# A change to a kernel

A Trainium2 kernel in raw Bass. Each change is traced through the code before it is run; then its result is given, and at the end why.

## The inputs

The reference program's inputs, by name, type and shape:

~~~text
x: float32 [64, 32, 256]
cond_2048: float32 [64, 256]
L0_cond_ada_w: float32 [256, 1536]
L0_cond_ada_b: float32 [1536]
L0_cond_qkv_w: float32 [256, 6144]
L0_cond_qkv_b: float32 [6144]
L0_cond_out_w: float32 [2048, 256]
L0_cond_out_b: float32 [256]
L0_cond_ffn_w1: float32 [256, 1024]
L0_cond_ffn_b1: float32 [1024]
L0_cond_ffn_w2: float32 [1024, 256]
L0_cond_ffn_b2: float32 [256]
L1_cond_W_ih: float32 [256, 768]
L1_cond_W_hh: float32 [256, 768]
L1_cond_b_ih: float32 [768]
L1_cond_b_hh: float32 [768]
L2_cond_rms_weight: float32 [256]
L2_cond_Wk: float32 [256, 256]
L2_cond_Wo: float32 [256, 256]
L2_cond_ln_gamma: float32 [256]
L2_cond_ln_beta: float32 [256]
L3_cond_coupling: float32 [256, 256]
L3_cond_bias: float32 [256]
~~~

## The kernel

This version passes the check below. Parts that the changes do not touch are left out, as marked.

~~~python
import numpy as np
import concourse.bass as bass
from concourse import mybir
F32 = mybir.dt.float32
F32R = mybir.dt.float32r
BF16 = mybir.dt.bfloat16
ACT = mybir.ActivationFunctionType
ALU = mybir.AluOpType
AX = mybir.AxisListType
P = 128
B, T, D = 64, 32, 256
KC = D // P
TOK = B * T
NG = 4
GT = TOK // NG
GB = B // NG
# ... lines 17 to 24 left out
NBLK, BLK = 8, T // 8
# ... lines 26 to 48 left out
SHIFT1, SCALE1, GATE1, SHIFT2, SCALE2, GATE2 = range(6)
SOFT = ("max", "sub", "sum", "recip", "norm", "tr0", "tr1", "tr2", "tr3")
GATE = ("gate0", "add0", "gate1", "add1")
# ... lines 52 to 75 left out
def build(nc, xT, cond, ada_w, qkv_w, out_w, ffn_w1, ffn_w2, w_ih, w_hh, wk, wo, coup, vecs, out):
# ... lines 77 to 91 left out
    with ctx:
        x_all, ada, vec, cnd, ones, eps_t, gb, idle, perm = row(
            base, ("x_all", [P, KC, TOK], F32), ("ada", [P, 12, B], F32), ("vec", [P, NVEC], F32),
            ("cnd", [P, KC, B], F32), ("ones", [P, P], F32),
            ("eps_t", [P, 8], F32), ("gb", [P, 8], F32), ("idle", [P, P], BF16))
        W_hi, W_lo, a_w = row(perm, ("W_hi", [P, NU, KC, 3, HU * DH], F32R), ("W_lo", [P, NU, KC, 3, HU * DH], F32R))
        (wo_hi, wo_lo, stage, rs, x_hi0, x_lo0, x_hi1, x_lo1, qk, V, Pr, BD, o_hi, o_lo, mx, sm, a_end) = row(
            a_w, ("wo_hi", [P, HEADS, D], F32R), ("wo_lo", [P, HEADS, D], F32R), ("stage", [P, 3, HU * DH], F32),
            ("rs", [P, GT], F32),
# ... lines 101 to 108 left out
        x_hi, x_lo, xc, sq = (x_hi0, x_hi1), (x_lo0, x_lo1), (xc0, xc1), (sq0, sq1)
        q_off = perm + 2 * 48 * KB + 32 * KB + 6 * KB + 4 * KB * 2 + 2 * KB + 8 * KB
        ada_sb, _ = place("ada_sb", [P, KC, 6 * D], F32, q_off)
        (f1_raw, f2_raw, f1_hi, f1_lo, f2_hi, f2_lo, m_hi, m_lo, g_hi, g_lo, f_w) = row(
            perm, ("f1_raw", [P, KC, MLP], F32), ("f2_raw", [P, MC, D], F32),
            ("f1_hi", [P, KC, MLP], F32R), ("f1_lo", [P, KC, MLP], F32R),
            ("f2_hi", [P, MC, D], F32R), ("f2_lo", [P, MC, D], F32R),
            ("m_hi", [P, KC, GT], F32R), ("m_lo", [P, KC, GT], F32R),
            ("g_hi", [P, MC, GT], F32R), ("g_lo", [P, MC, GT], F32R))
        assert f_w <= a_w
        (xtb, xtb_end) = row(a_w, ("xtb", [P, KC, T + 1, B], F32))
        (xorig, fc, fsq, frs, gel, ysc, ih_raw, hh, ih_hi, ih_lo, wk_sb, wo_sb, cp, blk, blk_part, f_end) = row(
            xtb_end, ("xorig", [P, KC, TOK], F32), ("fc", [P, KC, GT], F32),
            ("fsq", [P, KC, GT], F32), ("frs", [P, GT], F32), ("gel", [P, 2, GT], F32), ("ysc", [P, GT], F32),
            ("ih_raw", [P, KC, 3 * D], F32), ("hh", [P, KC, 3 * D], F32),
            ("ih_hi", [P, KC, 3 * D], F32R), ("ih_lo", [P, KC, 3 * D], F32R),
            ("wk_sb", [P, KC, D], F32), ("wo_sb", [P, KC, D], F32), ("cp", [P, KC, D], F32),
            ("blk", [P, KC, NBLK, B], F32), ("blk_part", [P, KC, B], F32))
        (gi, y_hi, y_lo, ht, ar, az, rg, zg, zcg, ng, zh, rn, pn, zn, g_end) = row(
            perm, ("gi", [P, 6, T, B], F32), ("y_hi", [P, KC, TOK], F32R), ("y_lo", [P, KC, TOK], F32R),
            ("ht", [P, 2, KC, B], F32), *[(n, [P, KC, B], F32) for n in (
                "ar", "az", "rg", "zg", "zcg", "ng", "zh", "rn", "pn", "zn")])
        (frs4, s_r2, s_sc, s_at, s_wb, l_end) = row(
            perm, ("frs4", [P, T, B], F32), ("s_r2", [P, NBLK * B], F32), ("s_sc", [P, NBLK, B], F32), ("s_at", [P, NBLK, B], F32),
            ("s_wb", [P, NBLK, B], F32))
        assert l_end <= perm + 48 * KB
        yt, yt2, _ = row(perm + 48 * KB, ("yt", [P, KC, T, B], F32), ("yt2", [P, KC, T, B], F32))
        (wqr, wo_c, wo_m, s_mx, s_rs, att, blk_old, s_end) = row(
            g_end, ("wqr", [P, KC, P], F32), ("wo_c", [P, KC, D], F32), ("wo_m", [P, KC], F32), ("s_mx", [P, 2, B], F32),
            ("s_rs", [P, NBLK * B], F32), ("att", [P, KC, B], F32), ("blk_old", [P, KC, B], F32))
        keys, keys2, k_end = row(xtb_end + 24 * KB, ("keys", [P, KC, NBLK * B], F32), ("keys2", [P, KC, NBLK * B], F32))
        assert g_end <= a_w and s_end <= a_w and k_end <= xtb_end + 32 * KB
        RKN = ("q", "qraw", "q2", "q3", "q4", "w", "w4", "Z2", "Z3", "Z4", "E1", "U3", "U4", "V3", "V4", "m", "b4", "P", "D0", "D1", "D2", "th0", "th1")
        rk = {}
        off = xtb_end
        for n in RKN:
            rk[n], off = place("rk_" + n, [P, KC, B], F32, off)
        cpc, ident, db, off = row(off, ("cpc", [P, KC, D], F32), ("ident", [P, P], F32), ("db", [P, 8], F32))
        assert off <= xtb_end + 24 * KB
        ps = ctx.enter_context(nc.psum_tensor("ps", [P, 8, 512], F32))
        PJ = (0, 1)
        SB = 2
        OB = (3, 4)
        YB = (5, 6)
        TB = 7
        RK_PSUM = (("t3", 0, 0), ("U2", 0, 1), ("s1", 0, 2), ("s2", 0, 3),
                   ("s3", 0, 2), ("s4", 0, 3), ("qsq", 1, 0), ("V5", 6, 0))
        for n, bank, slot in RK_PSUM:
            rk[n] = ps[:, bank, KC * B * slot:KC * B * (slot + 1)].rearrange("p (c b) -> p c b", b=B)
        RK_BANK = ((SB, OB[0]), (OB[1], YB[0]))
        R_BANK, Z_BANK, N_BANK = (SB, OB[0]), (OB[1], YB[0]), (YB[1], TB)
        MEAN_BANK, VAR_BANK = (*PJ, *YB), (*OB, *PJ)
        def sem(name):
            return ctx.enter_context(nc.semaphore(name))
        ld_x, ld_x0, ld_v, ld_ada = sem("ld_x"), sem("ld_x0"), sem("ld_v"), sem("ld_ada")
        ld_w = [sem(f"ld_w{i}") for i in range(2)]
        ld_ffn = [sem(f"ld_ffn{i}") for i in range(2)]
        ld_stage, ld_late = sem("ld_stage"), sem("ld_late")
        consts, ada_mm, ada_dn, w_hi0, w_rdy, pool_w, wo_rdy = (sem(n) for n in (
            "consts", "ada_mm", "ada_dn", "w_hi0", "w_rdy", "pool_w", "wo_rdy"))
        ln_pe, ln_dve, ln_act, ln_pool, x1_hi, x1_lo = (sem(n) for n in (
# ... lines 170 to 175 stand in the diff
            "l2_pe", "l2_dve", "l2_act", "l2_pool", "m_hi_s", "m_lo_s", "fw_hi", "fw_lo"))
        up_done, gel_done, glo_done, down_done, fgate, ffn_out = (sem(n) for n in (
            "up_done", "gel_done", "glo_done", "down_done", "fgate", "ffn_out"))
        iw_hi, iw_lo, y0_hi, y0_lo, y_part, y_split, gi_mm, gi_act = (sem(n) for n in (
            "iw_hi", "iw_lo", "y0_hi", "y0_lo", "y_part", "y_split", "gi_mm", "gi_act"))
        h0, gru_pe, gru_act, gru_dve, gru_out = (sem(n) for n in ("h0", "gru_pe", "gru_act", "gru_dve", "gru_out"))
        p_pe, p_dve, p_act, p_keys, p_mean, p_cen, p_y, p_sq, p_var, p_dev, p_norm, p_beta, p_fin, blk_done, blk7 = (
            sem(n) for n in ("p_pe", "p_dve", "p_act", "p_keys", "p_mean", "p_cen", "p_y", "p_sq", "p_var", "p_dev",
                             "p_norm", "p_beta", "p_fin", "blk_done", "blk7"))
        rk_pe, rk_act, rk_dve, rk_pool, rk0, db_done, id_ones, id_done, stored = (sem(n) for n in (
            "rk_pe", "rk_act", "rk_dve", "rk_pool", "rk0", "db_done", "id_ones", "id_done", "stored"))
        def col(name, i):
            return vec[:, VEC[name] + i:VEC[name] + i + 1]
        def ada_rows(which, g, c=None):
            lo = 2 * which
            bs = bass.ds(g * GB, GB) if not isinstance(g, int) else slice(g * GB, g * GB + GB)
            if c is not None:
                return ada[:, lo + c, bs].unsqueeze(2).to_broadcast([P, GB, T])
            return ada[:, lo:lo + 2, bs].unsqueeze(3).to_broadcast([P, KC, GB, T])
        def group(tile, g, c=None):
            ts = bass.ds(g * GT, GT) if not isinstance(g, int) else slice(g * GT, g * GT + GT)
            return tile[:, :, ts] if c is None else tile[:, c, ts]
        def by_batch(ap):
            return ap.rearrange("p (b t) -> p b t", t=T)
        def quarter(tile, j, c=None):
            rows = tile[:, :, 8 * j:8 * j + 8, :]
            return rows.rearrange("p c t b -> p c (t b)") if c is None else rows[:, c].rearrange("p t b -> p (t b)")
        def by_row(tile, j):
            return tile[:, 8 * j:8 * j + 8, :].rearrange("p t b -> p (t b)").unsqueeze(1).to_broadcast([P, KC, GT])
        counts_from_one = {"pe": (pv_done, out_done, down_done),
                           "act": (gel_done,),
                           "dve": (olo_done, gate_done, glo_done, fgate, rk_dve),
                           "pool": (ffn_out,)}
        def start_counts(engine, name):
            for s in counts_from_one[name]:
                engine.sem_inc(s, RK_START - 2 if s is rk_dve else 1)
        block = ctx.enter_context(nc.Block())
        @block.sync
        def _(sp):
            sp.dma_start(vec[:, :], vecs).then_inc(ld_v, 16)
            sp.dma_start(cnd[:, :, :], cond).then_inc(ld_v, 16)
            sp.dma_start(x_all[:, :, 0:GT], xT[:, :, 0:GT]).then_inc(ld_x0, 16)
            sp.dma_start(ada_sb[:, :, :], ada_w).then_inc(ld_ada, 16)
            sp.dma_start(BD[:, 0:12, :].rearrange("p a b -> p (a b)"), qkv_w[0, :, 0, :]).then_inc(ld_w[0], 16)
            sp.dma_start(stage[:, :, :].rearrange("p a b -> p (a b)"), qkv_w[0, :, 1, :]).then_inc(ld_w[1], 16)
            sp.dma_start(x_all[:, :, GT:TOK], xT[:, :, GT:TOK]).then_inc(ld_x, 16)
            n = 0
            for u in range(1, NU + 1):
                for kc in range(KC if u < NU else 0):
                    if n == 0:
                        sp.wait_ge(w_rdy, 2)
                    else:
                        sp.wait_ge(pool_w, 2 * n)
                    sp.dma_start(stage[:, :, :].rearrange("p a b -> p (a b)"),
                                 qkv_w[u, :, kc, :]).then_inc(ld_stage, 16)
                    n += 1
                sp.wait_ge(pool_w, 2 * n)
                sp.dma_start(stage[:, 0:2, :].rearrange("p a b -> p (a b)"),
                             out_w[:, HU * (u - 1) * D:HU * u * D]).then_inc(ld_stage, 16)
                n += 1
            sp.wait_ge(proj_done, 12 * NU * NG)
            sp.dma_start(f1_raw[:, :, :], ffn_w1).then_inc(ld_ffn[0], 16)
            sp.dma_start(f2_raw[:, :, :], ffn_w2).then_inc(ld_ffn[1], 16)
            sp.wait_ge(gate_done, 1 + len(GATE) * NG)
            sp.wait_ge(out_done, 1 + HEADS * NG)
            sp.dma_start(xorig[:, :, :], xT).then_inc(ld_late, 16)
            sp.dma_start(ih_raw[:, :, :], w_ih).then_inc(ld_late, 16)
            sp.dma_start(hh[:, :, :], w_hh).then_inc(ld_late, 16)
            sp.dma_start(wk_sb[:, :, :], wk).then_inc(ld_late, 16)
            sp.dma_start(wo_sb[:, :, :], wo).then_inc(ld_late, 16)
            sp.dma_start(cp[:, :, :], coup).then_inc(ld_late, 16)
            for i in range(4):
                sp.wait_ge(rk_pool, rk_pool_count(8 * (i + 1), "store") if i < 3 else len(RK_POOL) * T)
                sp.dma_start(out[:, :, 8 * i:8 * i + 8, :], xtb[:, :, 8 * i:8 * i + 8, :]).then_inc(stored, 16)
            sp.wait_ge(stored, 64)
        @block.tensor
        def _(pe):
            start_counts(pe, "pe")
            def three(out_, pairs, first=True, last=True):
                n = 3 * len(pairs)
                i = 0
                for lh, ll, rh, rl in pairs:
                    for lhsT, rhs in ((lh, rh), (ll, rh), (lh, rl)):
                        r = pe.matmul(out_, lhsT, rhs, start=first and i == 0, stop=last and i == n - 1)
                        i += 1
                return r
            def stat(src, s):
# ... lines 263 to 269 stand in the diff
                else:
# ... lines 271 to 276 stand in the diff
                kind, i = piece
                p = {"q": 2 * i, "k": 2 * i + 1, "v": 8 + i}[kind]
                if p == 0:
                    if u == 0:
                        pe.wait_ge(x1_lo, ng + 1)
                        pe.wait_ge(w_rdy, 2)
                    else:
                        pe.wait_ge(pool_w, 6 * u - 2)
                if p >= 2 or n:
                    pe.wait_ge(act_evac if p % 2 == 0 else dve_evac, 6 * n + p // 2)
                o = ps[:, PJ[p % 2], :]
                xh, xl = x_hi[ng % 2], x_lo[ng % 2]
                if kind == "v":
                    ts = slice(i * P, i * P + P)
                    r = three(o, [(xh[:, c, ts], xl[:, c, ts], W_hi[:, u, c, 2, :], W_lo[:, u, c, 2, :])
                                  for c in range(KC)])
                else:
                    t, hs = "qk".index(kind), slice(i * DH, i * DH + DH)
                    r = three(o, [(W_hi[:, u, c, t, hs], W_lo[:, u, c, t, hs], xh[:, c, :], xl[:, c, :])
                                  for c in range(KC)])
                r.then_inc(proj_done, 1)
            def scores(n, h):
                pe.wait_ge(act_evac, 6 * n + h + 1)
                pe.wait_ge(dve_evac, 6 * n + h + 1)
                if h == 0 and n:
                    pe.wait_ge(soft, len(SOFT) * (n - 1) + 2)
                for i in range(NT):
                    for j in range(BT):
                        t = slice(i * P + j * T, i * P + j * T + T)
                        r = pe.matmul(ps[j * T:j * T + T, SB, (i * HU + h) * T:(i * HU + h) * T + T],
                                      qk[:, 0, h % 2, t], qk[:, 1, h % 2, t], start=True, stop=True)
                r.then_inc(scores_done, 1)
            def pv(U, h):
                if h == 0:
                    pe.wait_ge(soft, len(SOFT) * (U + 1))
                    pe.wait_ge(act_evac, 6 * (U + 1))
                    pe.wait_ge(dve_evac, 6 * (U + 1))
                pe.wait_ge(olo_done, 1 + 4 * U + max(h - 1, 0))
                for i in range(NT):
                    r = pe.matmul(ps[:, OB[h % 2], i * P:i * P + P], V[:, i, h * DH:h * DH + DH],
                                  BD[:, i * HU + h, :], start=True, stop=True)
                r.then_inc(pv_done, 1)
            def head_sum(U, u, h, g):
                pe.wait_ge(olo_done, 1 + 4 * U + h + 1)
                if h == 0:
                    pe.wait_ge(pool_w, 6 * (u + 1) if u < 3 else 20)
                    if u == 0:
                        pe.wait_ge(gate_done, 1 + len(GATE) * g)
                k = HU * u + h
                for c in range(KC):
                    cs = slice(c * P, c * P + P)
                    r = three(ps[:, YB[c], :], [(wo_hi[:, k, cs], wo_lo[:, k, cs], o_hi[:, h % 2, :], o_lo[:, h % 2, :])],
                              first=k == 0, last=k == HEADS - 1)
                r.then_inc(out_done, 1)
            pe.wait_ge(consts, 1)
            ln_mean(0)
            pe.wait_ge(ld_v, 32)
            pe.wait_ge(ld_ada, 16)
            for j in range(12):
                for c in range(KC):
                    r = pe.matmul(ps[:, YB[j // 6], (j % 6) * B:(j % 6) * B + B], ada_sb[:, c, j * P:j * P + P],
                                  cnd[:, c, :], start=c == 0, stop=c == KC - 1)
            r.then_inc(ada_mm, 1)
            ln_var(0)
            FIRST = [("q", 0), ("k", 0), ("q", 1), ("k", 1), ("S", 0), ("q", 2), ("k", 2), ("S", 1), ("q", 3), ("k", 3),
                     ("S", 2), ("v", 0), ("S", 3), ("v", 1), ("v", 2), ("v", 3)]
            STEP = [("q", 0), ("k", 0), ("q", 1), ("k", 1), ("S", 0), ("q", 2), ("k", 2), ("S", 1), ("PV", 0), ("q", 3),
                    ("PV", 1), ("k", 3), ("Y", 0), ("S", 2), ("PV", 2), ("Y", 1), ("PV", 3), ("S", 3), ("v", 0),
                    ("Y", 2), ("v", 1), ("v", 2), ("v", 3), ("Y", 3)]
            def run(order, U, u, g, project):
                n = U + 1 if U is not None else 0
                ng = 0 if U is None else g if u < NU - 1 else g + 1
                un = (u + 1) % NU if U is not None else 0
                for kind, i in order:
                    if kind == "PV":
                        pv(U, i)
                    elif kind == "Y":
                        head_sum(U, u, i, g)
                    elif not project:
                        pass
                    elif kind == "S":
                        scores(n, i)
                    else:
                        proj(n, ng, un, (kind, i))
            run(FIRST, None, 0, 0, True)
            def l2_mean(g):
                pe.wait_ge(gate_done, 1 + len(GATE) * (g + 1))
                if not isinstance(g, int) or g:
# ... lines 365 to 374 stand in the diff
                    if not last and u == 0:
                        ln_mean(g + 1)
                    if not last and u == 1:
                        ln_var(g + 1)
                    if last and u == 1:
                        l2_mean(0)
                    if last and u == 2:
                        l2_var(0)
                    run(STEP, U, u, g, not (last and u == NU - 1))
            for g in range(NG):
                attention(g, g == NG - 1)
            def ffn(g, last):
                pe.wait_ge(m_lo_s, g + 1)
                for m in range(MC):
                    if not last and m == 0:
                        l2_mean(g + 1)
                    if not last and m == 4:
                        l2_var(g + 1)
                    pe.wait_ge(gel_done, 1 + 2 * (MC * g + max(m - 1, 0)))
                    ms = slice(m * P, m * P + P)
                    three(ps[:, PJ[m % 2], :], [(f1_hi[:, c, ms], f1_lo[:, c, ms], m_hi[:, c, :], m_lo[:, c, :])
                                                for c in range(KC)]).then_inc(up_done, 1)
                for c in range(KC):
                    pe.wait_ge(fgate, 1 + KC * g)
                    pe.wait_ge(gate_done, 1 + len(GATE) * NG)
                    pe.wait_ge(fw_lo, 2)
                    cs = slice(c * P, c * P + P)
                    for m in range(MC):
                        if c == 0:
                            pe.wait_ge(glo_done, 1 + MC * g + m + 1)
                        r = three(ps[:, YB[c], :], [(f2_hi[:, m, cs], f2_lo[:, m, cs], g_hi[:, m, :], g_lo[:, m, :])],
                                  first=m == 0, last=m == MC - 1)
                    r.then_inc(down_done, 1)
            pe.wait_ge(fw_lo, 1)
            with pe.Fori(0, NG - 1) as g:
                ffn(g, False)
            ffn(NG - 1, True)
            def keep_warm(n, bank=TB):
                for _ in range(n):
                    pe.matmul(ps[:, bank, 0:P], idle[:, :], idle[:, :], start=True, stop=True)
            def input_gates(j, lo, hi):
                for i in range(lo, hi):
                    m, c, term = i // 6, i % 6 // 3, i % 3
                    if i == 0:
                        pe.wait_ge(y0_lo if j == 0 else y_split, KC if j == 0 else 1 + 8 * (j - 1))
                    if i % 6 == 0 and 6 * j + m > 1:
                        pe.wait_ge(gi_act, 6 * j + m - 1)
                    ms, js = slice(m * P, m * P + P), slice(GT * j, GT * j + GT)
                    r = pe.matmul(ps[:, PJ[m % 2], :], (ih_hi if term != 1 else ih_lo)[:, c, ms],
                                  (y_hi if term != 2 else y_lo)[:, c, js], start=i % 6 == 0, stop=i % 6 == 5)
                    if i % 6 == 5:
                        r.then_inc(gi_mm, 1)
            def state_tile(t, part, c, k, bank, twice=True):
                ms = slice((KC * part + c) * P, (KC * part + c) * P + P)
                h_ = ht[:, t % 2, k, :]
                if twice:
                    return pe.matmul(ps[:, bank[c], 0:2 * B], hh[:, k, ms], h_.unsqueeze(1).to_broadcast([P, 2, B]),
                                     start=k == 0, stop=k == KC - 1)
                return pe.matmul(ps[:, bank[c], 0:B], hh[:, k, ms], h_, start=k == 0, stop=k == KC - 1)
            def mean_mm(j):
                pe.wait_ge(gru_out, 8 * (j + 1))
                for c in range(KC):
                    r = pe.matmul(ps[:, MEAN_BANK[j], :], ones[:, :], xtb[:, c, 8 * j:8 * j + 8, :].rearrange("p t b -> p (t b)"),
# ... lines 438 to 451 left out
            def rms_old():
                for k in range(KC):
                    r = pe.matmul(ps[:, PJ[1], 0:OLD * B], ones[:, :], keys2[:, k, 0:OLD * B], start=k == 0, stop=k == KC - 1)
                r.then_inc(p_pe, 1)
            def pool_ahead(t):
                if t == 24:
                    pe.wait_ge(gi_act, 6 * NG)
# ... lines 459 to 471 left out
            def recur(t):
# ... lines 473 to 486 left out
                if j < NG - 1:
# ... lines 488 to 502 left out
            def rms7():
                pe.wait_ge(p_act, at(0, POOL_ACT, "square7"))
                for k in range(KC):
                    r = pe.matmul(ps[:, OB[0], 0:B], ones[:, :], keys2[:, k, OLD * B:], start=k == 0, stop=k == KC - 1)
# ... lines 507 to 512 left out
            def att_out():
                pe.wait_ge(p_dve, at(0, POOL_DVE, "att1"))
                for c in range(KC):
                    for k in range(KC):
                        r = pe.matmul(ps[:, TB, c * B:c * B + B], wo_c[:, k, c * P:c * P + P], att[:, k, :],
# ... lines 518 to 526 left out
            for j in range(4):
                pe.wait_ge(p_sq, j + 1)
                for c in range(KC):
                    r = pe.matmul(ps[:, VAR_BANK[j], :], ones[:, :],
# ... lines 531 to 575 left out
        def _(act):
            start_counts(act, "act")
            def ln_square(g):
                act.wait_ge(ln_dve, 2 * g + 1)
                act.activation(sq[g % 2][:, :, :], xc[g % 2][:, :, :], ACT.Square).then_inc(ln_act, 1)
            def ln_sqrt(g):
                act.wait_ge(ln_pe, 2 * g + 2)
                if g:
                    act.wait_ge(ln_pool, 3 * g)
                act.activation(rs[:, :], ps[:, TB, :], ACT.Sqrt, bias=eps_t[:, 0:1]).then_inc(ln_act, 1)
            def high(g):
                act.wait_ge(ln_pool, 3 * g + 3)
                act.activation(x_hi[g % 2][:, :, :], xc[g % 2][:, :, :], ACT.Copy).then_inc(x1_hi, 1)
            def query(n, u, h):
                act.wait_ge(proj_done, 12 * n + 2 * h + 1)
# ... lines 591 to 596 left out
            def value(n, i):
                act.wait_ge(proj_done, 12 * n + 8 + i + 1)
# ... lines 599 to 612 left out
            for kc, src in enumerate((BD[:, 0:12, :].rearrange("p a b -> p (a b)"),
                                      stage[:, :, :].rearrange("p a b -> p (a b)"))):
                act.wait_ge(ld_w[kc], 16)
                act.activation(W_hi[:, 0, kc, :, :].rearrange("p a b -> p (a b)"), src, ACT.Copy).then_inc(w_hi0, 1)
# ... lines 617 to 622 left out
            def l2_square(g):
                act.wait_ge(l2_dve, 2 * g + 1)
                if not isinstance(g, int) or g:
                    act.wait_ge(l2_pe, 2 * g)
                first = isinstance(g, int) and g == 0
                act.activation((sq[0] if first else fsq)[:, :, :], (xc[0] if first else fc)[:, :, :], ACT.Square).then_inc(l2_act, 1)
            def l2_sqrt(g):
                act.wait_ge(l2_pe, 2 * g + 2)
                if not isinstance(g, int) or g:
                    act.wait_ge(l2_pool, 3 * g)
                act.activation((rs if isinstance(g, int) and g == 0 else frs)[:, :], ps[:, TB, :], ACT.Sqrt, bias=eps_t[:, 0:1]).then_inc(l2_act, 1)
            def m_high(g):
                act.wait_ge(l2_pool, 3 * g + 3)
                if not isinstance(g, int) or g:
                    act.wait_ge(up_done, MC * g)
                else:
                    act.wait_ge(proj_done, 12 * NU * NG)
                act.activation(m_hi[:, :, :], (xc[0] if isinstance(g, int) and g == 0 else fc)[:, :, :], ACT.Copy).then_inc(m_hi_s, 1)
# ... lines 641 to 671 left out
            for g in range(NG):
                attention(g, g == NG - 1)
# ... lines 674 to 692 left out
            with act.Fori(0, NG - 1) as g:
                ffn(g, False)
            ffn(NG - 1, True)
            act.wait_ge(ld_late, 96)
            act.activation(ih_hi[:, :, :], ih_raw[:, :, :], ACT.Copy).then_inc(iw_hi, 1)
            act.wait_ge(down_done, 1 + KC * NG)
            for c in range(KC):
                act.wait_ge(ffn_out, 1 + 4 * (NG - 1) + 2 * c + 2)
# ... lines 701 to 708 left out
            def recur(t):
# ... lines 710 to 721 left out
                if j < NG - 1:
# ... lines 723 to 750 left out
            def squares(j):
# ... lines 752 to 767 left out
            squares(0)
            squares(1)
            inverse_dev(0)
            squares(2)
            inverse_dev(1)
            squares(3)
# ... lines 774 to 782 left out
            for t in range(T):
                def dve_done(name, step=t):
                    act.wait_ge(rk_dve, RK_START + at(step, RK_DVE, name))
                def tanhs(k, src, step, names):
                    for c in range(KC):
                        if step >= 0:
                            dve_done(names[c], step)
                        act.activation(rk[f"th{k % 2}"][:, c, :], rk[src][:, c, :], ACT.Tanh).then_inc(rk_act, 1)
                def square(src, factor):
                    act.activation(rk["qsq"][:, :, :], rk[src][:, :, :], ACT.Square, scale=factor ** 0.5).then_inc(rk_act, 1)
# ... lines 793 to 809 left out
        def _(dve):
            start_counts(dve, "dve")
            dve.memset(idle[:, :], 0.0)
            dve.memset(ones[:, :], 1.0 / D)
            dve.memset(eps_t[:, :], LN_EPS).then_inc(consts, 1)
            def ln_center(g):
                dve.wait_ge(ln_pe, 2 * g + 1)
                if g > 1:
                    dve.wait_ge(proj_done, 48 * (g - 1))
                dve.tensor_tensor(xc[g % 2][:, :, :], group(x_all, g),
                                  ps[:, TB, :].unsqueeze(1).to_broadcast([P, KC, GT]), ALU.subtract).then_inc(ln_dve, 1)
            def ln_recip(g):
                dve.wait_ge(ln_act, 2 * g + 2)
                dve.reciprocal(rs[:, :], rs[:, :]).then_inc(ln_dve, 1)
            def low(g):
                dve.wait_ge(x1_hi, g + 1)
                dve.tensor_tensor(x_lo[g % 2][:, :, :], xc[g % 2][:, :, :], x_hi[g % 2][:, :, :].bitcast(F32), ALU.subtract).then_inc(x1_lo, 1)
            def key(n, u, h):
                dve.wait_ge(proj_done, 12 * n + 2 * h + 2)
                if h >= 2 or n:
                    dve.wait_ge(scores_done, 4 * n + h - 1)
                dve.tensor_scalar(qk[:, 1, h % 2, :], ps[:, PJ[1], :], col("qkv_b", HEADS + HU * u + h), None,
                                  ALU.add).then_inc(dve_evac, 1)
            def value(n, i):
                dve.wait_ge(proj_done, 12 * n + 8 + i + 1)
# ... lines 835 to 837 left out
            def out_low(U, u, h):
                dve.wait_ge(ohi_done, 4 * U + h + 1)
                dve.scalar_tensor_tensor(o_lo[:, h % 2, :], ps[:, OB[h % 2], :], col("qkv_b", 2 * HEADS + HU * u + h),
                                         o_hi[:, h % 2, :].bitcast(F32), ALU.add, ALU.subtract).then_inc(olo_done, 1)
# ... lines 842 to 845 left out
            def soft_a(U):
# ... lines 847 to 849 left out
                if U % NU == 1 and U > NU:
                    dve.wait_ge(gate_done, 1 + len(GATE) * (U // NU))
# ... lines 852 to 865 left out
            def l2_center(g):
                dve.wait_ge(l2_pe, 2 * g + 1)
                if not isinstance(g, int) or g:
                    dve.wait_ge(m_lo_s, g)
                else:
                    dve.wait_ge(proj_done, 12 * NU * (NG - 1))
                dve.tensor_tensor((xc[0] if isinstance(g, int) and g == 0 else fc)[:, :, :], group(x_all, g),
                                  ps[:, TB, :].unsqueeze(1).to_broadcast([P, KC, GT]), ALU.subtract).then_inc(l2_dve, 1)
            def l2_recip(g):
                dve.wait_ge(l2_act, 2 * g + 2)
                f = rs if isinstance(g, int) and g == 0 else frs
                dve.reciprocal(f[:, :], f[:, :]).then_inc(l2_dve, 1)
            def m_low(g):
                dve.wait_ge(m_hi_s, g + 1)
                dve.tensor_tensor(m_lo[:, :, :], (xc[0] if isinstance(g, int) and g == 0 else fc)[:, :, :], m_hi[:, :, :].bitcast(F32), ALU.subtract).then_inc(m_lo_s, 1)
            def gate(g):
                scratch = Pr[:, :, :].rearrange("p a s -> p (a s)")
                dve.wait_ge(out_done, 1 + 16 * g + 16)
                dve.wait_ge(soft, len(SOFT) * min(NU * g + NU + 1, NU * NG))
                for c in range(KC):
                    if c:
                        dve.wait_ge(gate_done, 1 + at(g, GATE, "add0"))
                    dve.scalar_tensor_tensor(by_batch(scratch), by_batch(ps[:, YB[c], :]), col("out_b", c),
                                             ada_rows(GATE1, g, c), ALU.add, ALU.mult).then_inc(gate_done, 1)
                    dve.wait_ge(gate_done, 1 + at(g, GATE, f"gate{c}"))
                    dve.tensor_tensor(group(x_all, g, c), group(x_all, g, c), scratch, ALU.add).then_inc(gate_done, 1)
# ... lines 892 to 894 left out
            for j in range(12):
                one = 1.0 if j // 2 in (SCALE1, SCALE2) else 0.0
                r = dve.tensor_scalar(ada[:, j, :], ps[:, YB[j // 6], (j % 6) * B:(j % 6) * B + B], col("ada_b", j), one,
                                      ALU.add, ALU.add)
            r.then_inc(ada_dn, 1)
            ln_recip(0)
            for kc, src in enumerate((BD[:, 0:12, :].rearrange("p a b -> p (a b)"),
                                      stage[:, :, :].rearrange("p a b -> p (a b)"))):
                dve.wait_ge(w_hi0, kc + 1)
                dve.tensor_tensor(W_lo[:, 0, kc, :, :].rearrange("p a b -> p (a b)"), src,
# ... lines 905 to 956 left out
            for g in range(NG):
                attention(g, g == NG - 1)
            def ffn(g, last):
# ... lines 960 to 969 left out
                for c in range(KC):
                    dve.wait_ge(down_done, 1 + KC * g + c + 1)
                    dve.wait_ge(ffn_out, 1 + 4 * g + 2 * c)
                    dve.scalar_tensor_tensor(by_batch(ysc[:, :]), by_batch(ps[:, YB[c], :]), col("ffn_b2", c),
                                             ada_rows(GATE2, g, c), ALU.add, ALU.mult).then_inc(fgate, 1)
            dve.wait_ge(fw_hi, 2)
            dve.tensor_tensor(f2_lo[:, :, :], f2_raw[:, :, :], f2_hi[:, :, :].bitcast(F32), ALU.subtract).then_inc(fw_lo, 1)
            with dve.Fori(0, NG - 1) as g:
                ffn(g, False)
            ffn(NG - 1, True)
            dve.wait_ge(iw_hi, 1)
            dve.tensor_tensor(ih_lo[:, :, :], ih_raw[:, :, :], ih_hi[:, :, :].bitcast(F32), ALU.subtract).then_inc(iw_lo, 1)
            dve.wait_ge(down_done, 1 + KC * NG)
            dve.wait_ge(glo_done, 1 + MC * NG)
# ... lines 984 to 988 left out
            dve.tensor_tensor(gb[:, 0:4], vec[:, VEC["b_ih"]:VEC["b_ih"] + 4], vec[:, VEC["b_hh"]:VEC["b_hh"] + 4], ALU.add)
# ... lines 990 to 1004 left out
            dve.wait_ge(ffn_out, 1 + 4 * NG)
            dve.tensor_scalar(db[:, 0:KC], vec[:, VEC["l3_bias"]:VEC["l3_bias"] + KC], C_, -C_ * SHIFT, ALU.mult,
                              ALU.add).then_inc(db_done, 1)
            dve.tensor_scalar(cpc[:, :, :], cp[:, :, :], C_, None, ALU.mult)
            dve.tensor_copy(rk["qraw"][:, :, :], cnd[:, :, :])
            dve.tensor_scalar(rk["P"][:, :, :], cnd[:, :, :], C_, -C_ * SHIFT, ALU.mult, ALU.add).then_inc(rk_dve, 1)
# ... lines 1011 to 1014 left out
            def recur(t):
# ... lines 1016 to 1024 left out
                def pre_r(c):
                    pe_(f"r{c}")
                    dve.tensor_tensor(ar[:, c, :], ps[:, R_BANK[c], 0:B], gate(0, c), ALU.add).then_inc(gru_dve, 1)
                def pre_z(c):
                    pe_(f"z{c}")
                    dve.tensor_tensor(az[:, c, :], ps[:, Z_BANK[c], 0:B], gate(1, c), ALU.add).then_inc(gru_dve, 1)
                def r_hn(c):
                    pe_(f"hn{c}")
                    act_(f"r{c}")
                    dve.scalar_tensor_tensor(rn[:, c, :], ps[:, N_BANK[c], 0:B], col("b_hh", 4 + c), rg[:, c, :],
                                             ALU.add, ALU.mult).then_inc(gru_dve, 1)
                def pre_n(c):
                    mine(f"r_hn{c}")
                    dve.tensor_tensor(pn[:, c, :], rn[:, c, :], gate(2, c), ALU.add).then_inc(gru_dve, 1)
# ... lines 1039 to 1044 left out
                def state(c):
# ... lines 1046 to 1048 left out
                    dve.tensor_tensor(new[:, c, :], zn[:, c, :], zh[:, c, :], ALU.add).then_inc(gru_dve, 1)
# ... lines 1050 to 1073 left out
            dve.tensor_tensor(blk[:, :, OLD, :], blk_old[:, :, :], ht[:, T % 2, :, :], ALU.add).then_inc(blk7, 1)
# ... lines 1075 to 1080 left out
            def scored(part, cols, score_ps, rms_ps):
# ... lines 1082 to 1084 left out
                act_done_(f"sq{part}")
                step(f"resid{part}", dve.scalar_tensor_tensor(resid[:, cols], rms_ps, LN_EPS, s_r2[:, cols], ALU.add, ALU.mult))
# ... lines 1087 to 1112 left out
            step("awo", dve.tensor_tensor(awo, ps[:, TB, 0:KC * B].rearrange("p (c b) -> p c b", b=B),
                                          s_mx[:, 0, :].unsqueeze(1).to_broadcast([P, KC, B]), ALU.mult))
            done("awo")
            def add_att(j):
                dve.wait_ge(p_cen, 2 * j + 2)
                for c in range(KC):
                    rows = yt[:, c, 8 * j:8 * j + 8, :]
                    r = dve.tensor_tensor(rows, rows, awo[:, c, :].unsqueeze(1).to_broadcast([P, 8, B]), ALU.add)
# ... lines 1121 to 1137 left out
            dve.tensor_tensor(quarter(xtb, 0), quarter(xtb, 0), quarter(yt, 0), ALU.add).then_inc(rk0, 1)
# ... lines 1139 to 1142 left out
            M, Ad, Su = ALU.mult, ALU.add, ALU.subtract
# ... lines 1144 to 1184 left out
                inc(dve.tensor_tensor(half("q3", 0), a2, half("w", 0), Su))
                inc(dve.tensor_tensor(half("q3", 1), coupling(2, 1), half("w", 1), Su))
                pool("b4")
                inc(STT(r_["s2"], r_["q2"], W2, r_["s1"], M, Ad))
                mine("q3b")
                inc(STT(r_["Z4"], r_["q3"], 2 * (1 - A_ * C_), r_["b4"], M, Ad))
                mine("s2")
                inc(STT(r_["s3"], r_["q3"], W3, r_["s2"], M, Ad))
                act_done("sq3")
                inc(STT(r_["w"], r_["qsq"], -2 * C_, r_["q3"], Ad, M))
                a3 = coupling(3, 0)
                mine("w3")
                inc(STT(half("q4", 0), a3, 2.0, half("w", 0), M, Su))
                inc(STT(half("q4", 1), coupling(3, 1), 2.0, half("w", 1), M, Su))
                mine("q4b")
                inc(STT(r_["s4"], r_["q4"], W4, r_["s3"], M, Ad))
                mine("s4")
                inc(dve.tensor_scalar(r_["P"], r_["s4"], C_ * (CLAMP - SHIFT), C_ * (-CLAMP - SHIFT), ALU.min, ALU.max))
                act_done("sq4")
                inc(STT(r_["w4"], r_["qsq"], -(C_ + 1) / 3, r_["q4"], Ad, M))
                mine("P")
                inc(dve.tensor_tensor(r_["E1"], r_[f"D{(t + 1) % 3}"], r_["P"], Su))
                a4 = coupling(4, 0)
                mine("w4")
                inc(STT(half("qraw", 0), a4, 1 / 3, half("w4", 0), M, Su))
                inc(STT(half("qraw", 1), coupling(4, 1), 1 / 3, half("w4", 1), M, Su))
            dve.wait_ge(rk_dve, RK_START + len(RK_DVE) * T)
            dve.tensor_scalar(r_["q"], r_["qraw"], CLAMP, -CLAMP, ALU.min, ALU.max).then_inc(rk_dve, 1)
        @block.gpsimd
        def _(pool):
            start_counts(pool, "pool")
            TT, TS = pool.tensor_tensor, pool.tensor_scalar
            def modulate(buf, factors, which_scale, which_shift, g, s_dve, s_pool):
                pool.wait_ge(s_dve, 2 * g + 2)
                TT(buf[:, :, :], buf[:, :, :], factors[:, :].unsqueeze(1).to_broadcast([P, KC, GT]), ALU.mult).then_inc(s_pool, 1)
                pool.wait_ge(s_pool, 3 * g + 1)
                b4 = buf[:, :, :].rearrange("p c (b t) -> p c b t", t=T)
                for i, (which, op) in enumerate(((which_scale, ALU.mult), (which_shift, ALU.add))):
                    for c in range(KC):
                        r = TT(b4[:, c], b4[:, c], ada_rows(which, g, c), op)
                    r.then_inc(s_pool, 1)
                    if i == 0:
                        pool.wait_ge(s_pool, 3 * g + 2)
            pool.wait_ge(ada_dn, 1)
            modulate(xc[0], rs, SCALE1, SHIFT1, 0, ln_dve, ln_pool)
            n = 0
            def split(hi, lo, src):
                nonlocal n
                pool.wait_ge(ld_stage, 16 * (n + 1))
                TS(hi, src, 1.0, 0.0, ALU.mult, ALU.add).then_inc(pool_w, 1)
                pool.wait_ge(pool_w, 2 * n + 1)
                TT(lo, src, hi.bitcast(F32), ALU.subtract).then_inc(pool_w, 1)
                n += 1
            flat = stage[:, :, :].rearrange("p a b -> p (a b)")
            for u in range(1, NU + 1):
                for kc in range(KC if u < NU else 0):
                    split(W_hi[:, u, kc, :, :].rearrange("p a b -> p (a b)"),
                          W_lo[:, u, kc, :, :].rearrange("p a b -> p (a b)"), flat)
# ... lines 1243 to 1250 stand in the diff
                    TT(ysc[:, :], ysc[:, :], group(x_all, g, c), ALU.add).then_inc(ffn_out, 1)
                    if c == 0:
                        pool.wait_ge(ld_late, 96)
                    pool.wait_ge(ffn_out, 1 + 4 * g + 2 * c + 1)
                    dst = xtb[:, c, 0:T, bass.ds(g * GB, GB)] if not isinstance(g, int) else xtb[:, c, 0:T, g * GB:g * GB + GB]
                    TT(dst.rearrange("p t b -> p b t"), by_batch(ysc[:, :]), by_batch(group(xorig, g, c)),
                       ALU.add).then_inc(ffn_out, 1)
            modulate(xc[0], rs, SCALE2, SHIFT2, 0, l2_dve, l2_pool)
            with pool.Fori(0, NG - 1) as g:
                modulate(fc, frs, SCALE2, SHIFT2, g + 1, l2_dve, l2_pool)
                finish(g)
            finish(NG - 1)
            def split_inputs(j):
                t8, at8 = slice(8 * j, 8 * j + 8), slice(GT * j, GT * j + GT)
                for c in range(KC):
                    r = pool.tensor_copy(y_hi[:, c, at8], xtb[:, c, t8, :].rearrange("p t b -> p (t b)"))
                r.then_inc(y_part, 1)
                pool.wait_ge(y_part, 1)
                TT(y_lo[:, :, at8], xtb[:, :, t8, :].rearrange("p c t b -> p c (t b)"), y_hi[:, :, at8].bitcast(F32),
                   ALU.subtract).then_inc(y_split, 1)
            def split_row(t):
                bs = slice(B * t, B * t + B)
                pool.tensor_copy(y_hi[:, :, bs], xtb[:, :, t, :]).then_inc(y_part, 1)
                pool.wait_ge(y_part, 1 + t - 2 * 8 + 1)
                TT(y_lo[:, :, bs], xtb[:, :, t, :], y_hi[:, :, bs].bitcast(F32), ALU.subtract).then_inc(y_split, 1)
            def keep_state(t):
                row_ = xtb[:, :, t, :]
                if t == T - 1:
                    pool.wait_ge(blk_done, 3 * NBLK - 1)
                    TT(blk_old[:, :, :], blk_part[:, :, :], row_, ALU.add).then_inc(blk_done, 1)
                    pool.wait_ge(blk_done, 3 * NBLK)
                pool.wait_ge(gru_dve, at(t, GRU_DVE, "h1"))
                TT(row_, row_, ht[:, (t + 1) % 2, :, :], ALU.add).then_inc(gru_out, 1)
                n, i = t // BLK, t % BLK
                if i and t < T - 1:
                    pool.wait_ge(gru_out, t + 1)
                    if i > 1:
                        pool.wait_ge(blk_done, (BLK - 1) * n + i - 1)
                    so_far = xtb[:, :, t - 1, :] if i == 1 else blk_part[:, :, :]
                    to = blk_part[:, :, :] if i < BLK - 1 else blk[:, :, n, :]
                    TT(to, so_far, row_, ALU.add).then_inc(blk_done, 1)
            pool.wait_ge(ffn_out, 1 + 4 * NG)
            pool.wait_ge(down_done, 1 + KC * NG)
            split_inputs(1)
            for t in range(T):
                keep_state(t)
                if t < 8 * (NG - 2):
                    split_row(t + 16)
            pool.memset(xtb[:, :, T, :], 0.0)
            r_ = {n: rk[n][:, :, :] for n in rk}
            pool.memset(r_["m"], 1.0).then_inc(id_ones, 1)
            pool.wait_ge(id_ones, 1)
            pool.affine_select(ident[:, :], rk["m"][:, :, :].rearrange("p c b -> p (c b)"), [[-1, P]], ALU.is_equal, 0.0, base=0,
                               channel_multiplier=1).then_inc(id_done, 1)
            for j in range(4):
                pool.wait_ge(p_cen, 2 * j + 2)
                for c in range(KC):
                    r = TS(quarter(xtb, j, c), quarter(xtb, j, c), col("ln_beta", c), None, ALU.add)
                r.then_inc(p_beta, 1)
            def add_in(j, c):
                pool.wait_ge(p_norm, j + 1)
                pool.wait_ge(p_beta, j + 1)
                return TT(quarter(xtb, j, c), quarter(xtb, j, c), quarter(yt, j, c), ALU.add)
# ... lines 1314 to 1316 left out
            TT(r_["U3"], r_["D0"], r_["V3"], ALU.subtract).then_inc(rk_pool, 1)
# ... lines 1318 to 1320 left out
            def keep(t):
# ... lines 1322 to 1324 left out
                TT(xtb[:, :, t, :], xtb[:, :, t, :], r_["q"], ALU.add).then_inc(rk_pool, 1)
            for t in range(T):
# ... lines 1327 to 1334 left out
                TT(r_["U4"], drow, r_["V4"], ALU.subtract).then_inc(rk_pool, 1)
                dve_("q2b")
                TT(r_["m"], r_["q2"], r_["q"], ALU.subtract).then_inc(rk_pool, 1)
                pool.wait_ge(rk_pool, rk_pool_count(t, "m"))
                TT(r_["b4"], r_["U4"], r_["m"], ALU.add).then_inc(rk_pool, 1)
# ... lines 1340 to 1343 left out
                if t + 1 < T:
                    act_("V3")
                    TT(r_["U3"], dnext, r_["V3"], ALU.subtract).then_inc(rk_pool, 1)
# ... lines 1347 to 1380 left out
~~~

## The check

Each version is built for the chip and then run in the instruction-level simulator with its race detector on. The run must end, and the outputs must be finite and agree with the reference within bounds. A version can fail by a data race, a semaphore race, a deadlock, NaN or inf, wrong values, a read of memory that it has not written, or a refusal by the build. The simulator fills memory that was never written with NaN and refuses most reads of bytes that still belong to an earlier tile.

## Change 1, to the kernel above

~~~diff
--- before.py
+++ after.py
@@ -170,6 +170,7 @@
             "ln_pe", "ln_dve", "ln_act", "ln_pool", "x1_hi", "x1_lo"))
         proj_done, act_evac, dve_evac, scores_done, soft, exp_done = (sem(n) for n in (
             "proj_done", "act_evac", "dve_evac", "scores_done", "soft", "exp_done"))
+        x_sum, sq_sum = sem("x_sum"), sem("sq_sum")
         pv_done, ohi_done, olo_done, out_done, gate_done = (sem(n) for n in (
             "pv_done", "ohi_done", "olo_done", "out_done", "gate_done"))
         l2_pe, l2_dve, l2_act, l2_pool, m_hi_s, m_lo_s, fw_hi, fw_lo = (sem(n) for n in (
@@ -263,7 +264,14 @@
                 for c in range(KC):
                     r = pe.matmul(ps[:, TB, :], ones[:, :], src[c], start=c == 0, stop=c == KC - 1)
                 r.then_inc(s, 1)
+            def stat_of_sum(src, s):
+                pe.matmul(ps[:, TB, :], ones[:, :], src, start=True, stop=True).then_inc(s, 1)
             def ln_mean(g):
+                if g > 1:
+                    pe.wait_ge(x_sum, g - 1)
+                    pe.wait_ge(ln_act, 2 * g)
+                    stat_of_sum(sq[g % 2][:, 0, :], ln_pe)
+                    return
                 if g:
                     pe.wait_ge(ln_act, 2 * g)
                     pe.wait_ge(ld_x, 16)
@@ -271,6 +279,10 @@
                     pe.wait_ge(ld_x0, 16)
                 stat([group(x_all, g, c) for c in range(KC)], ln_pe)
             def ln_var(g):
+                if g > 1:
+                    pe.wait_ge(sq_sum, g - 1)
+                    stat_of_sum(sq[g % 2][:, 0, :], ln_pe)
+                    return
                 pe.wait_ge(ln_act, 2 * g + 1)
                 stat([sq[g % 2][:, c, :] for c in range(KC)], ln_pe)
             def proj(n, ng, u, piece):
@@ -365,10 +377,17 @@
                     pe.wait_ge(l2_act, 2 * g)
                 else:
                     pe.wait_ge(ln_act, 2 * NG)
+                    pe.wait_ge(x_sum, NG - 1)
+                    stat_of_sum(sq[0][:, 0, :], l2_pe)
+                    return
                 stat([group(x_all, g, c) for c in range(KC)], l2_pe)
             def l2_var(g):
+                if isinstance(g, int) and g == 0:
+                    pe.wait_ge(sq_sum, NG - 1)
+                    stat_of_sum(sq[0][:, 0, :], l2_pe)
+                    return
                 pe.wait_ge(l2_act, 2 * g + 1)
-                stat([(fsq if not isinstance(g, int) or g else sq[0])[:, c, :] for c in range(KC)], l2_pe)
+                stat([fsq[:, c, :] for c in range(KC)], l2_pe)
             def attention(g, last):
                 for u in range(NU):
                     U = NU * g + u
@@ -1243,8 +1262,22 @@
                 hs = slice(HU * (u - 1), HU * u)
                 split(wo_hi[:, hs, :].rearrange("p a b -> p (a b)"), wo_lo[:, hs, :].rearrange("p a b -> p (a b)"),
                       flat[:, 0:HU * D])
-            for g in range(1, NG):
+            def sum_inputs(g, to):
+                TT(to[:, 0, :], group(x_all, g, 0), group(x_all, g, 1), ALU.add).then_inc(x_sum, 1)
+            def sum_squares(of, squares, count):
+                pool.wait_ge(squares, count)
+                TT(of[:, 0, :], of[:, 0, :], of[:, 1, :], ALU.add).then_inc(sq_sum, 1)
+            modulate(xc[1], rs, SCALE1, SHIFT1, 1, ln_dve, ln_pool)
+            pool.wait_ge(ld_x, 16)
+            for g in range(2, NG):
+                if g == NG - 1:
+                    pool.wait_ge(ln_pe, 4)
+                sum_inputs(g, sq[g % 2])
+                sum_squares(sq[g % 2], ln_act, 2 * g + 1)
                 modulate(xc[g % 2], rs, SCALE1, SHIFT1, g, ln_dve, ln_pool)
+            pool.wait_ge(gate_done, 1 + len(GATE))
+            sum_inputs(0, sq[0])
+            sum_squares(sq[0], l2_act, 1)
             def finish(g):
                 for c in range(KC):
                     pool.wait_ge(fgate, 1 + KC * g + c + 1)
~~~

### Trace

1. The diff, hunk by hunk.
 - Two semaphores, `x_sum` and `sq_sum`.
 - PE `ln_mean(g>1)`: waits `x_sum >= g-1` and `ln_act >= 2g`, then one matmul from `sq[g%2][:,0,:]` into bank TB.
 - PE `ln_var(g>1)`: waits `sq_sum >= g-1` in place of `ln_act >= 2g+1`.
 - PE `l2_mean(0)`: adds `x_sum >= 3`, reads `sq[0][:,0]`. `l2_var(0)`: waits `sq_sum >= 3` in place of `l2_act >= 1`.
 - Pool: modulate(1) is peeled; `ld_x` wait; sums for g=2 and g=3 before their modulates; then `gate_done >= 5` and the sums for the second norm of group 0.

2. The names: `x_sum, sq_sum = sem("x_sum"), sem("sq_sum")` binds two objects. Operands: `sq` and `x_all` are F32 in SBUF, each slice [P, GT] with GT = 2048/4 = 512. Pool touches no PSUM here. The matmul output is 512 fp32, one bank; `ones` is F32 as before. `start=True, stop=True` makes a complete group. Legal.

3. Values. The old mean summed ones·x over both chunks; the new one adds the chunks first and multiplies once by 1/D. The same number up to rounding. For squares, `of[:,0] + of[:,1]` in place likewise. No value changes if the timing holds.

4. Counts. `x_sum`: g=2 gives 1, g=3 gives 2, the last 3. PE waits g-1 = 1, 2, and NG-1 = 3. `sq_sum` likewise 1, 2, 3. Both are raised by Pool alone. Could PE see a count early? Each increment sits on the summing instruction and fires at its completion, so no.

5. `sum_inputs(2, sq[0])`: who last used `sq[0]`? ACT wrote it in `ln_square(0)`, PE read it in `ln_var(0)`, which raises `ln_pe` to 2. Pool precedes this by `modulate(xc[1], ..., 1)`, whose first wait is `ln_dve >= 4`. DVE's `ln_recip(1)` gives count 4 after `ln_act >= 4`, which follows `ln_pe >= 4` in `ln_sqrt(1)`. So `ln_var(0)` and `ln_var(1)` are complete. Reads of `x_all` groups 2 are covered by `ld_x >= 16`. Closed.

6. `sum_inputs(3, sq[1])`: PE read `sq[1]` in `ln_var(1)`, `ln_pe` 4, waited explicitly. ACT's `ln_square(1)` writer is earlier still. Closed.

7. Then ACT's `ln_square(g)` overwrites `sq[g%2]` while PE reads the sum in `ln_mean(g)`. ACT waits `ln_dve >= 2g+1`; `ln_center(g)` waits `ln_pe >= 2g+1`, raised by that very matmul. For g=2: `ln_pe` 5, `ln_dve` 5, then the square. The read is done, and Pool's write before it through `x_sum`. Closed.

8. `sum_squares(sq[g%2], ln_act, 2g+1)`: `ln_act` is 2 per group, square then sqrt. For g=2 the value 5 is the square of group 2; for g=3, 7 is its square. The sqrt of group g needs `ln_pe` 2g+2, which follows `ln_var`, which needs `sq_sum`. So 2g+1 means exactly the square. `ln_var(g)` then reads after Pool's in-place add. Closed.

9. Is there a circular wait in the first norm? Pool for g=2: x_sum 1 is issued early. It then blocks on `ln_act >= 5`. That needs `ln_center(2)`: `ln_pe >= 5` and `proj_done >= 48`. PE reaches `ln_mean(2)` in attention(1), u=0. What does PE need from Pool before it? `pool_w` counts are all from the weight splits, which precede the group loop in Pool's program. `x1_lo` for group 1 needs `ln_pool` 6, from modulate(1), also before. `proj_done >= 48` is reached in unit 3 of group 0, before group 1's attention. `ln_mean(2)` also waits `ln_act >= 4`, available. So Pool's block is released.

10. Then Pool needs `ln_dve >= 6` for modulate(2), which follows `ln_var(2)` at u=1 of attention(1), enabled by `sq_sum` 1. For g=3, `ln_pe >= 4` long holds; x_sum 2 is raised; `ln_act >= 7` comes from `ln_mean(3)` at attention(2) u=0. Projections for group 3 begin at u=3 of attention(2), after modulate(3). No cycle.

11. Does `sum_inputs(3)` read x_all while gates alter it? Gate g writes only group g: gate(3) waits for out_done 65 and comes last. Group 3 is summed after modulate(2), well before; group 2 too is read before `ln_mean(2)`. gate(2) needs `out_done >= 49`, reached in attention(2), after PE passed `ln_mean(2)`. gate(3) needs attention(3). Ordered through `x_sum`: PE waits it before the later matmuls that raise `out_done`. Closed.

12. The second norm, group 0. `pool.wait_ge(gate_done, 1 + len(GATE))`: 1 + 4 = 5. `gate_done` starts at 1, and gate(0) adds four. So 5 means gate(0) is complete. Then `x_all` group 0 is read. Destination `sq[0]`: last users are `ln_square(2)`, the sum, and PE's `ln_var(2)`. Pool has passed modulate(3), whose `ln_dve >= 8` wait implies `ln_pe >= 8`, so `ln_var(2)` (count 6) is done. Closed.

13. PE `l2_mean(0)` runs in attention(3) at u=1 and waits `x_sum >= 3`. Pool after modulate(3) needs only `gate_done` 5, held by then. The matmul writes TB; the old TB reader `ln_sqrt(3)` is closed by the surviving `pe.wait_ge(ln_act, 2 * NG)`. For `ln_mean(2)` and (3) `ln_act >= 2g` does the same.

14. `l2_square(0)` writes `sq[0]` from `xc[0]` after `l2_dve >= 1`, which follows `l2_pe >= 1`, the matmul's completion. Pool then waits `l2_act >= 1`, adds in place, raises `sq_sum` 3, and PE `l2_var(0)` reads. TB overwritten by `l2_var`: its reader `l2_center(0)` finished before `l2_square`, which finished before `sq_sum`. The same chain closes TB for `ln_var(2)` and (3), where the direct wait was removed.

15. Does `l2_var` in the loop lose a needed branch? `l2_var(g+1)` with a register g, not int, keeps `l2_act >= 2g+1` and `fsq`. `l2_mean` likewise keeps its else branch out.

16. Does something overlap `sq[0]` or `sq[1]` in memory? `sq0`, `sq1` come from the left-out row lines, between `rs` and `a_w`'s tail or after. `ada_sb` at `q_off` is read by PE for the ada matmuls, before `ln_var(0)` on PE. The left-out layout limits this, yet `sq[0]` already carried squares in these windows. What of its new earlier windows? `sq[0]` is now written from `ln_var(1)`'s completion on, `sq[1]` from `ln_var(2)`'s. Later buffers such as `xtb` or `xorig` arrive after `gate_done >= 17`: the `xorig` load waits `gate_done` 17 and `out_done`, not Pool's sum. `x_hi`/`x_lo` are separate names.

17. Pool reads its own ACT-written squares through a semaphore, and its two inputs and output lie in the same partitions, so cores need nothing from each other. Modulate(1)'s `ln_dve >= 4` is not affected by the peel. The following `modulate(xc[0], ..., l2_dve, l2_pool)` waits `l2_dve >= 2`, which needs `l2_var(0)`, after Pool's `sq_sum` 3 in program order. No cycle.

18. Weighing. The riskiest new access is Pool writing x sums into `sq[0]` for g=2 while PE could still read old squares; `ln_dve >= 4` inside the peeled modulate(1) closes it, and `ln_pe >= 4` closes g=3. The wait cycle through `ln_act >= 5` and 7 also unwinds. What remains is only the unprinted placement of `sq`. The forecast is that the version passes.

Verdict before the run: it passes the check (chance of passing: 85 in 100).

### Result

The version failed with a data race.

~~~text
RaceCondition: Single-core race (core 0)
WRITE(sq0_75) without proper synchronization with prior op READ(x_hi0_63) which is PE instruction #540, but this WRITE is only synchronized with PE instructions through #368.
Prior Instruction I-858 :  PE Matmult out=[dt.float32@ps_set+512:[[4096, 128], [1, 512]]] in=[dt.float32r@x_hi0_63_set:[[1024, 128], [1, 512]], dt.float32r@W_lo_58_set+9856:[[12288, 128], [1, 128]]] start_tensor_calc=False stop_tensor_calc=False tile_size=(128, 128) tile_position=(0, 0) 
Current Instruction I-11735 :  PL TensorTensor wait:S[ld_x]>=16 out=[dt.float32@sq0_75_set:[[1024, 128], [1, 512]]] in=[dt.float32@x_all_49_set+1024:[[4096, 128], [1, 512]], dt.float32@x_all_49_set+3072:[[4096, 128], [1, 512]]] op=AluOpType.add  update:S[x_sum]++1
~~~

## Trying a fix

The message says Pool's write of `sq0`, the first `sum_inputs`, with `x_sum` as its update, is not ordered after PE #540, a read of `x_hi0`; Pool is ordered only through PE #368. So `sq0` shares bytes with `x_hi0`; step 16 treated them as separate names. Offset 9856 in `W_lo` is 3*3072 + 512 + 128: unit 3, key head 1, in group 0. `ln_dve >= 4` covers `ln_var(1)` at u=1 only. Formerly `ln_square(2)` wrote there after `ln_center(2)`, which waits `proj_done >= 48`; `sum_inputs(g, sq[g % 2])` overtakes that guard. Pool must wait for group g-2's projections: 48 and 96. The last sum needs group 2's, 144, as in `l2_center(0)`. `sq1` likely overlaps `x_hi1` likewise.

~~~diff
--- before.py
+++ after.py
@@ -1273,8 +1273,10 @@
                 if g == NG - 1:
                     pool.wait_ge(ln_pe, 4)
+                pool.wait_ge(proj_done, 12 * NU * (g - 1))
                 sum_inputs(g, sq[g % 2])
                 sum_squares(sq[g % 2], ln_act, 2 * g + 1)
                 modulate(xc[g % 2], rs, SCALE1, SHIFT1, g, ln_dve, ln_pool)
             pool.wait_ge(gate_done, 1 + len(GATE))
+            pool.wait_ge(proj_done, 12 * NU * (NG - 1))
             sum_inputs(0, sq[0])
             sum_squares(sq[0], l2_act, 1)
~~~

Each sum now follows the last projection that reads the shared bytes. The new risk is a deadlock. Before `ln_mean(2)`, `ln_mean(3)` and `l2_mean(0)`, PE has already issued 60, 108 and 168 projection increments, above 48, 96 and 144. The next group's projections need the preceding modulate, which Pool runs before each new wait. No cycle appears. A further overlap in the left-out placements is the remaining doubt, a small one. Chance of passing: 90 in 100.

The patched version passed the check.

The run confirms that the waits on `proj_done` clear the report without a deadlock; the patched version was not run on a chip. The patch cures the fault. No run tested the 96 and 144 waits alone, and the 96 rests on a likely `sq1` overlap in left-out lines. Each of the three sums gives up its overlap with the last projections of the group it waits for. `pool.wait_ge(ln_pe, 4)` was already implied by the `ln_dve >= 4` of modulate(1), and the 96 implies it too.

## Why change 1 failed

The rule, from the message and the Trainium skill's page "Trainium Architecture — The Big Picture", is that unsynchronised concurrent access to the same memory by two engines is a hazard; here one of the two writes. In the printed lines before the change only ACT wrote `sq`, ordered by DVE's waits in `ln_center` for g > 1 and in `l2_center(0)`; Pool's early sums bypassed both. A chip could project from an overwritten `x_hi`, so harm is possible; the failing version was not run there.

The trace in hindsight. Step 16 went wrong. It asked whether `sq[0]` overlaps anything, then closed with "`x_hi`/`x_lo` are separate names" and "`sq[0]` already carried squares in these windows". Separate names do not mean separate bytes, and the new write can come before the old window opens.

Printed waits pointed to the overlap. `l2_center(0)` writes only `xc[0]`, feeding `l2_square` into `sq[0]`, yet waits for 12·NU·(NG−1) = 144, the last projections that read `x_hi[0]` and `x_lo[0]`. `m_high` has its own wait for 192, so the 144 most likely guards the memory of `xc[0]` or `sq[0]`.

Steps 5, 6 and 12 cleared only users under the name `sq`, although step 7 passed through `ln_center` and step 9 quoted `proj_done >= 48`. So the "Closed" of steps 5 and 12 is false for `sq[0]`, and that of step 6 rests on where `sq1` lies, which no printed line gives. Step 18 then named `ln_dve >= 4` and `ln_pe >= 4` as closing the writes; they close only the old reads of squares. The cycle analysis in steps 9, 10 and 17 stands.

To carry over. When a scratch buffer gets an earlier writer, list every wait that stood before its old first writer, including waits reached through a third engine, and ask which bytes each protects. A wait on readers of a differently named buffer can be a sign of shared addresses.
